# A change to a kernel

A Trainium2 kernel in raw Bass. Each change is traced through the code before it is run; then its result is given, and at the end why.

## The inputs

From the reference program:

~~~python
kernel_name = 'mk_gnn_preln_d2_gnn_r64_512ac5'
~~~

The reference program's inputs, by name, type and shape:

~~~text
x: float32 [100000, 128]
src: int32 [25000]
dst: int32 [25000]
edge_attr_128: float32 [25000, 128]
L0_gnn_msg_W1: float32 [384, 128]
L0_gnn_msg_b1: float32 [128]
L0_gnn_msg_W2: float32 [128, 128]
L0_gnn_msg_b2: float32 [128]
L0_gnn_upd_W1: float32 [256, 128]
L0_gnn_upd_b1: float32 [128]
L0_gnn_upd_W2: float32 [128, 128]
L0_gnn_upd_b2: float32 [128]
L0_gnn_ln_gamma: float32 [128]
L0_gnn_ln_beta: float32 [128]
L1_gnn_u: float32 [64, 128]
L1_gnn_W1a: float32 [256, 256]
L1_gnn_b1a: float32 [256]
L1_gnn_W1b: float32 [256, 128]
L1_gnn_b1b: float32 [128]
L1_gnn_W2a: float32 [384, 256]
L1_gnn_b2a: float32 [256]
L1_gnn_W2b: float32 [256, 128]
L1_gnn_b2b: float32 [128]
~~~

## The kernel

This version passes the check below. Parts that the changes do not touch are left out, as marked.

~~~python
from contextlib import ExitStack
import concourse.bass as bass
from concourse import mybir
F32 = mybir.dt.float32
BF16 = mybir.dt.bfloat16
I32 = mybir.dt.int32
ALU = mybir.AluOpType
ACT = mybir.ActivationFunctionType
P = 128
TILES = 4
GROUP = TILES * P
LN_EPS = 1e-5
NO_ROW = 1 << 20
class At:
    def __init__(self, turn, slot, per):
        self.turn, self.slot, self.per = turn, slot, per
# ... lines 17 to 22 left out
    def index(self):
# ... lines 24 to 27 left out
    def ring(self, n):
        return self.slot % n
    def uses(self, n, each=1):
        return self.turn * (self.per // n * each) + (self.slot // n + 1) * each
    def inside(self, groups):
        return not isinstance(self.turn, int) or 0 <= self.index < groups
    def quarter(self):
        return self.slot % 4, At(self.turn, self.slot // 4, self.per // 4)
def steps(eng, body, first, end, loop_turns, per):
    a, b = loop_turns
    if b > a:
        for i in range(first, a * per):
            body(At.number(i, per))
        with eng.Fori(a, b) as turn:
            for slot in range(per):
                body(At(turn, slot, per))
    for i in range(b * per if b > a else first, end):
        body(At.number(i, per))
def ring_landed(g, n, dmas=1):
    return g.uses(n, 16 * dmas)
def build(nc, x, edge_attr_T, src_cols, dst_cols, next_cols, dst_rows, prev_rows,
          bias_columns, bias_rows_f, free_rows, msg_W1, msg_W2, upd_W1, upd_W2, W1a, W1b, W2a, W2b, out):
    n_nodes, D = x.shape
    NG = -(-n_nodes // GROUP)
    EG = src_cols.shape[0]
    n_edges = EG * GROUP
    assert D == P and NG > 12 and EG >= 8
    x1_table = nc.dram_tensor("x1_scratch", [n_nodes + n_edges, D], F32, kind="Internal").ap()
    x1, x1_edge = x1_table[0:n_nodes, :], x1_table[n_nodes:n_nodes + n_edges, :]
    MAP_COLS = -(-n_nodes // P)
    row_map = nc.dram_tensor("row_map_scratch", [P * MAP_COLS, 1], I32, kind="Internal").ap()
    edge_row_d = nc.dram_tensor("edge_row_scratch", [EG, P, TILES], I32, kind="Internal").ap()
# ... lines 60 to 65 stand in the diff
    with ctx:
        def sb(name, shape, dt=F32):
            return ctx.enter_context(nc.sbuf_tensor(name, shape, dt))
        def sem(name):
            return ctx.enter_context(nc.semaphore(name))
        def sems(prefix, names):
            return {n: sem(f"{prefix}_{n}") for n in names.split()}
        def slot_sems(name, n):
            return [sem(f"{name}{k}") for k in range(n)]
        ident = sb("ident", [P, P])
        eps = sb("eps", [P, 1])
        free_b = sb("free_b", [P, 3, P])
        gamma_b, beta_b, b2b_b = (free_b[:, k, :] for k in range(3))
        msg_W1s = sb("msg_W1s", [P, 3, P])
        msg_W2s = sb("msg_W2s", [P, 1, P])
        upd_W1s = sb("upd_W1s", [P, 2, P])
        upd_W2s = sb("upd_W2s", [P, 1, P])
        W1as = sb("W1as", [P, 2, 2 * P])
        W1bs = sb("W1bs", [P, 2, P])
        W2as = sb("W2as", [P, 3, 2 * P])
        W2bs = sb("W2bs", [P, 2, P])
        cols = sb("cols", [P, 9])
        MSG_B1, MSG_B2, UPD_B1, B1A, B1B, B2A, GLOB = 0, 1, 2, 3, 5, 6, 8
        b2a_full = sb("b2a_full", [P, 2])
        ones3 = sb("ones3", [3, P], BF16)
        bias_f = sb("bias_f", [1, 2, P])
        bias_rest = sb("bias_rest", [1, 2, 2, P])
# ... lines 93 to 98 stand in the diff
        rowidx = sb("rowidx", [P, EG, TILES], I32)
        edge_row = sb("edge_row", [P, EG, TILES], I32)
        own_row = sb("own_row", [P, MAP_COLS], I32)
        ends = sb("ends", [1, 2, EG])
        carries = sb("carries", [1, EG + 1])
# ... lines 104 to 129 stand in the diff
        map_idx = [sb(f"map_idx_{k}", [P, TILES], I32) for k in range(2)]
        map_rows = [sb(f"map_rows_{k}", [P, TILES], I32) for k in range(2)]
        class Norms:
            def __init__(self, name):
                def two(what, *shape):
                    return [sb(f"{name}_{what}{k}", [P, 12, *shape]) for k in range(2)]
                self.stats = two("stats", 6)
                self.both, self.diff, self.sq = two("both"), two("diff"), two("sq")
                self.mean, self.sumsq, self.sd, self.rstd, self.shift = (
                    two("mean"), two("sumsq"), two("sd"), two("rstd"), two("shift"))
        node_norms, edge_norms = Norms("nn"), Norms("en")
        bank = [ctx.enter_context(nc.psum_tensor(f"bank{k}", big, F32)) for k in range(8)]
        hT_ps, v0_ps, v1_ps, o_ps, d_ps = bank[0:5]
        a_ps = bank[5:8]
        weights_in, bias_cols_in, edge_lists_in, bias_rows_in = map(
            sem, ("weights_in", "bias_cols_in", "edge_lists_in", "bias_rows_in"))
# ... lines 146 to 157 stand in the diff
        B = sems("b", "stats link var sd norms xsn xdn s_ps d_ps sT dT m_ps mT z_ps zT sum agg u_ps uT o_ps xb new")
        b_src_in, b_scattered, b_outidx_in = (slot_sems(f"b_{w}", 4) for w in ("src_in", "scattered", "outidx_in"))
        b_idx_in, b_xd_in, b_attr_in, b_same_in = (slot_sems(f"b_{w}_in", n) for w, n in (("idx", 4), ("xd", 4), ("attr", 2), ("same", 2)))
        N_WEIGHT_DMAS = 9
        N_COL_DMAS = 2
        MAP_TURNS = -(-EG // 4)
        A_STEPS = (-8, max(NG + 9, 4 * (EG + 2), 8 * MAP_TURNS + 2 * (EG + 1)))
        A_LOOP = (2, min((NG - 4) // 8, (EG - 2) // 2))
        SET_STEPS, SET_LOOP = (0, 8 * MAP_TURNS), (2, min(A_LOOP[1], (EG - 1) // 4))
        GET_STEPS, GET_LOOP = (8 * MAP_TURNS, A_STEPS[1]), (MAP_TURNS + 1, min(A_LOOP[1], MAP_TURNS + (EG - 1) // 4))
# ... lines 168 to 171 left out
        def first_phase_done(eng):
            eng.wait_ge(N["out"], NG)
            eng.wait_ge(A["new"], EG)
# ... lines 175 to 177 left out
        def wait_all(eng, pairs):
            for _, count_ in pairs:
                if not isinstance(count_, int):
                    eng.lower_val(count_)
            eng.wait_ge(ident_ready, 2)
            for semaphore, count_ in pairs:
                eng.wait_ge(semaphore, count_)
        NO_LOOP = (0, 0)
# ... lines 186 to 200 left out
        def idx_cols(t, g):
            return t[bass.ds(g.index, 1), :, :].rearrange("o p j -> (o p) j")
        block = ctx.enter_context(nc.Block())
        @block.sync
        def _(sp):
            def list_loads():
                sp.dma_start(cols[:, :], bias_columns).then_inc(bias_cols_in, 16)
# ... lines 208 to 212 left out
            def list_stores(i):
# ... lines 214 to 216 left out
                        sp.dma_start(bias_rows[k:k + 1, :, :], bias_parts[:, k, :, :]).then_inc(bias_rows_in, 16)
                if i == 0:
                    sp.wait_ge(L["idx"], 2)
                    sp.dma_start(rowidx_d.rearrange("g p j -> p g j"), rowidx[:, :, :]).then_inc(L["idx_out"], 16)
                    sp.wait_ge(L["same"], 1)
                    sp.dma_start(same_d, samer).then_inc(L["idx_out"], 16)
                    sp.wait_ge(map_own_ready, 2)
# ... lines 224 to 245 stand in the diff
                if g.inside(NG):
                    if (g + -4).inside(NG):
                        sp.wait_ge(N["xb"], (g + -4).done)
                        sp.wait_ge(N["xn"], (g + -4).done)
                    sp.dma_start(n_x[g.ring(4)][:, :], node_rows(x, g)).then_inc(n_x_in[g.ring(4)], 16)
                if isinstance(i.turn, int):
                    list_stores(i.index)
                q, e = i.quarter()
                f = e + 2
                if q == 0 and f.inside(EG):
                    r = f.ring(2)
                    if (f + -2).inside(EG):
                        sp.wait_ge(a_xs_in[r], ring_landed(f + -2, 2, TILES))
                        sp.wait_ge(a_xd_in[r], ring_landed(f + -2, 2, TILES))
                    sp.dma_start(srcidx[r][:, :], idx_cols(src_cols, f)).then_inc(a_idx_in[r], 16)
                    sp.dma_start(dstidx[r][:, :], idx_cols(dst_cols, f)).then_inc(a_idx_in[r], 16)
                f = e
                if q == 1 and f.inside(EG):
# ... lines 264 to 269 stand in the diff
                    sp.dma_start(edge_rows(x1_edge, f), tiles(a_new[0])).then_inc(a_stored[0], 16)
                f = e + 1
                if q == 3 and f.inside(EG):
                    r = f.ring(2)
                    if (f + -2).inside(EG):
                        sp.wait_ge(A["m_ps"], (f + -2).done)
                    sp.dma_start(a_attrT[r][:, :], edge_attr_T[:, bass.ds(f.index * GROUP, GROUP)]).then_inc(a_attr_in[r], 16)
                g = i + -3
                if g.inside(NG):
                    sp.wait_ge(N["x1"], g.done)
                    if last_group(g):
                        p = g + -1
                        sp.wait_ge(n_x1_stored[p.ring(8)], ring_landed(p, 8))
                    sp.dma_start(node_rows(x1, g), n_x1[g.ring(8)][:, :]).then_inc(n_x1_stored[g.ring(8)], 16)
                g = i + -8
                if g.inside(NG):
                    sp.wait_ge(N["out"], g.done)
                    if last_group(g):
                        p = g + -1
                        sp.wait_ge(n_out_stored[p.ring(2)], ring_landed(p, 2))
                    sp.dma_start(node_rows(out, g), n_out[g.ring(2)][:, :]).then_inc(n_out_stored[g.ring(2)], 16)
            def map_set_loads(m):
                r = m.ring(2)
                if (m + -2).inside(EG):
                    wait_all(sp, [(map_set[r], ring_landed(m + -2, 2, TILES))])
# ... lines 295 to 303 left out
            def map_get_step(i):
                step(i)
                m = map_group(i) + (1 - 4 * MAP_TURNS)
                if i.slot % 2 == 0 and m.inside(EG):
                    r = m.ring(2)
                    if (m + -2).inside(EG):
                        wait_all(sp, [(map_got[r], ring_landed(m + -2, 2, TILES))])
                    sp.dma_start(map_idx[r][:, :], idx_cols(src_cols, m)).then_inc(map_get_in[r], 16)
                m = map_group(i) + (-1 - 4 * MAP_TURNS)
                if i.slot % 2 == 0 and m.inside(EG):
                    r = m.ring(2)
                    wait_all(sp, [(map_got[r], ring_landed(m, 2, TILES))])
# ... lines 316 to 325 left out
            sp.wait_ge(L["rcount_out"], 16)
            def edge_step(i):
                g = i + 4
                if g.inside(EG):
                    r = g.ring(4)
                    if (g + -4).inside(EG):
                        sp.wait_ge(b_src_in[r], ring_landed(g + -4, 4, TILES))
                    sp.dma_start(srcidx[r][:, :], idx_cols(src_row_d, g)).then_inc(b_idx_in[r], 16)
                g = i + 3
                if g.inside(EG):
                    r = g.ring(4)
                    if (g + -4).inside(EG):
                        sp.wait_ge(B["xb"], (g + -4).done)
                        sp.wait_ge(B["xdn"], (g + -4).done)
                    sp.dma_start(tiles(b_xd[r]), edge_rows(x1_edge, g)).then_inc(b_xd_in[r], 16)
                g = i + 1
                if g.inside(EG):
                    r = g.ring(2)
                    if (g + -2).inside(EG):
                        wait_all(sp, [(B["m_ps"], (g + -2).done)])
                    sp.dma_start(b_attrT[r][:, :], edge_attr_T[:, bass.ds(g.index * GROUP, GROUP)]).then_inc(b_attr_in[r], 16)
                g = i
                if g.inside(EG):
# ... lines 349 to 354 left out
                    if (g + -4).inside(EG):
                        sp.wait_ge(b_scattered[r], ring_landed(g + -4, 4, TILES))
# ... lines 357 to 360 left out
        def _(pe):
            def transpose4(ps, src):
                for j in range(TILES):
                    last = pe.transpose(tile(ps, j), tile(src, j), ident[:, :])
                return last
            def product(ps, weights, h, parts):
                for k, (row, part) in enumerate(parts):
                    last = pe.matmul(ps[:, :], weights[:, row, h * P:(h + 1) * P], part[:, :],
                                     start=(k == 0), stop=(k == len(parts) - 1))
                return last
            def rows_product(ps, bias, parts, weights):
                if bias is not None:
                    pe.matmul(ps[:, :], ones3[:, :], bias_rows[:, bias, :], start=True, stop=False)
                for j in range(TILES):
                    for h, part in enumerate(parts):
                        last_of = h == len(parts) - 1
                        last = pe.matmul(tile(ps, j), tile(part, j), weights[:, h, :], start=(bias is None and h == 0),
                                         stop=(last_of and (bias is None or j == TILES - 1)))
                return last
            pe.wait_ge(ident_ready, 2)
            def step(i):
                q, e = i.quarter()
                g = i + -6
                if g.inside(NG):
                    pe.wait_ge(N["h1T"], g.done)
                    product(v0_ps, W2as, 0, [(0, n_h1T[g.ring(2)])]).then_inc(N["v0_ps"], 1)
# ... lines 387 to 395 stand in the diff
                if g.inside(NG):
                    pe.wait_ge(N["x1n"], g.done)
                    pe.wait_ge(N["hT"], (i + 0).done if i.inside(NG) else NG)
                    transpose4(hT_ps, n_x1n[g.ring(2)]).then_inc(N["h1T_ps"], 1)
                g = i
                if g.inside(NG):
                    pe.wait_ge(N["hT"], g.done)
                    if (g + -6).inside(NG):
                        pe.wait_ge(N["v0T"], (g + -6).done)
                    product(v0_ps, upd_W1s, 0, [(0, n_hT[g.ring(2)])]).then_inc(N["u_ps"], 1)
                g = i + -6
                if g.inside(NG):
                    if (g + -1).inside(NG):
                        pe.wait_ge(N["out"], (g + -1).done)
                    pe.wait_ge(N["v0T"], g.done)
                    pe.wait_ge(N["v1T"], g.done)
                    rows_product(o_ps, B2B, [n_v0T[g.ring(2)], n_v1T[g.ring(2)]], W2bs).then_inc(N["o_ps"], 1)
                f = e
                if q == 2 and f.inside(EG):
                    pe.wait_ge(A["sT"], f.done)
                    pe.wait_ge(A["dT"], f.done)
# ... lines 417 to 425 stand in the diff
                    if (i + -5).inside(NG):
                        pe.wait_ge(N["h1T"], (i + -5).done)
                    transpose4(hT_ps, n_xn[g.ring(4)]).then_inc(N["hT_ps"], 1)
                g = i
                if g.inside(NG):
                    if (g + -1).inside(NG):
                        pe.wait_ge(N["t"], (g + -1).done)
                    pe.wait_ge(N["uT"], g.done)
                    rows_product(d_ps, UPD_B2, [n_uT[g.ring(2)]], upd_W2s).then_inc(N["d_ps"], 1)
                f = e
# ... lines 436 to 442 stand in the diff
            steps(pe, step, A_STEPS[0], 0, NO_LOOP, 8)
            pe.wait_ge(weights_in, 16 * N_WEIGHT_DMAS)
            pe.wait_ge(bias_cols_in, 16 * N_COL_DMAS)
            for h in range(2):
# ... lines 447 to 456 stand in the diff
                g = i
                if g.inside(EG):
                    r = g.ring(2)
                    pe.wait_ge(B["sT"], g.done)
                    pe.wait_ge(b_attr_in[r], ring_landed(g, 2))
                    product(m_ps[0], W1as, 0, [(0, b_sT[r]), (1, b_attrT[r])])
                    product(m_ps[1], W1as, 1, [(0, b_sT[r]), (1, b_attrT[r])]).then_inc(B["m_ps"], 1)
                g = i + -1
                if g.inside(EG):
                    r = g.ring(2)
                    pe.wait_ge(B["dT"], g.done)
                    pe.wait_ge(B["agg"], g.done)
                    product(u_ps[0], W2as, 0, [(0, b_dT[r]), (1, b_agg[r])])
                    product(u_ps[1], W2as, 1, [(0, b_dT[r]), (1, b_agg[r])]).then_inc(B["u_ps"], 1)
                g = i
                if g.inside(EG):
                    r = g.ring(2)
                    pe.wait_ge(B["mT"], g.done)
                    product(z_ps, W1bs, 0, [(0, b_mT[0][r]), (1, b_mT[1][r])]).then_inc(B["z_ps"], 1)
                g = i + 1
                if g.inside(EG):
                    r = g.ring(2)
                    pe.wait_ge(B["xsn"], g.done)
                    transpose4(ta_ps, b_xsn[r]).then_inc(B["s_ps"], 1)
                    pe.wait_ge(B["xdn"], g.done)
                    transpose4(tb_ps, b_xdn[r]).then_inc(B["d_ps"], 1)
                g = i + -1
                if g.inside(EG):
                    r = g.ring(2)
                    if (g + -1).inside(EG):
                        pe.wait_ge(B["new"], (g + -1).done)
                    pe.wait_ge(B["uT"], g.done)
                    rows_product(d_ps, None, [b_uT[0][r], b_uT[1][r]], W2bs).then_inc(B["o_ps"], 1)
# ... lines 490 to 492 left out
        def _(act):
            def relu(out_, in_, bias=None):
                if bias is None:
                    return act.activation(out_[:, :], in_[:, :], ACT.Relu)
                return act.activation(out_[:, :], in_[:, :], ACT.Relu, bias=bias)
            def col(k):
                return cols[:, k:k + 1]
            def root(norms, r):
                return act.activation(norms.sd[r][:, :], norms.sumsq[r][:, :], ACT.Sqrt, bias=eps[:, :], scale=1.0 / D)
            def norm(norms, r, stream, dst, src):
                for j in range(TILES):
                    c = stream * TILES + j
                    last = act.activation(tile(dst, j), tile(src, j), ACT.Identity,
                                          bias=norms.shift[r][:, c:c + 1], scale=norms.rstd[r][:, c:c + 1])
# ... lines 507 to 513 left out
            def step(i):
                q, e = i.quarter()
                g = i + -6
                if g.inside(NG):
                    act.wait_ge(N["v0_ps"], g.done)
                    relu(n_v0T[g.ring(2)], v0_ps, b2a_full[:, 0:1]).then_inc(N["v0T"], 1)
                    act.wait_ge(N["v1_ps"], g.done)
                    relu(n_v1T[g.ring(2)], v1_ps, b2a_full[:, 1:2]).then_inc(N["v1T"], 1)
                f = e + -1
                if q == 1 and f.inside(EG):
                    act.wait_ge(A["u_ps"], f.done)
                    relu(a_uT[0], a_ps[2], col(UPD_B1)).then_inc(A["uT"], 1)
                g = i + -5
                if g.inside(NG):
                    act.wait_ge(N["h1T_ps"], g.done)
                    relu(n_h1T[g.ring(2)], hT_ps).then_inc(N["h1T"], 1)
                g = i
                if g.inside(NG):
                    act.wait_ge(N["u_ps"], g.done)
                    relu(n_uT[g.ring(2)], v0_ps, col(UPD_B1)).then_inc(N["uT"], 1)
                b = i + 1
                if b.inside(NG + 5):
                    act.wait_ge(N["norms"], b.done)
                g = i + -2
                if g.inside(NG):
                    if (g + -2).inside(NG):
                        act.wait_ge(N["scaled"], (g + -2).done)
                    norm(node_norms, b.ring(2), 1, n_that[g.ring(2)], n_t[g.ring(2)]).then_inc(N["that"], 1)
# ... lines 542 to 546 left out
                b = i + 2
                if b.inside(NG + 5):
                    act.wait_ge(N["var"], b.done)
                    root(node_norms, b.ring(2)).then_inc(N["sd"], 1)
                g = i + 1
                if g.inside(NG):
                    act.wait_ge(N["hT_ps"], g.done)
                    relu(n_hT[g.ring(2)], hT_ps).then_inc(N["hT"], 1)
# ... lines 555 to 566 stand in the diff
                    if (f + -1).inside(EG):
                        act.wait_ge(A["scaled"], (f + -1).done)
                    norm(edge_norms, e.ring(2), 2, a_that[0], a_t[0]).then_inc(A["that"], 1)
                b = e + 1
                if q == 3 and b.inside(EG + 2):
                    act.wait_ge(A["var"], b.done)
                    root(edge_norms, b.ring(2)).then_inc(A["sd"], 1)
                f = e
                if q == 1 and f.inside(EG):
                    act.wait_ge(A["s_ps"], f.done)
                    relu(a_sT[0], a_ps[0]).then_inc(A["sT"], 1)
                    act.wait_ge(A["d_ps"], f.done)
                    relu(a_dT[f.ring(2)], a_ps[1]).then_inc(A["dT"], 1)
            steps(act, step, A_STEPS[0], 0, NO_LOOP, 8)
            act.wait_ge(bias_cols_in, 16 * N_COL_DMAS)
            act.wait_ge(b2a_ready, 1)
            steps(act, step, 0, A_STEPS[1], A_LOOP, 8)
            def edge_step(i):
                ta_ps, tb_ps, z_ps, d_ps = bank[0:4]
                m_ps, u_ps = bank[4:6], bank[6:8]
                g = i
                if g.inside(EG):
                    r = g.ring(2)
                    act.wait_ge(B["m_ps"], g.done)
                    relu(b_mT[0][r], m_ps[0], col(B1A))
                    relu(b_mT[1][r], m_ps[1], col(B1A + 1)).then_inc(B["mT"], 1)
                g = i + -1
                if g.inside(EG):
                    r = g.ring(2)
                    act.wait_ge(B["u_ps"], g.done)
                    relu(b_uT[0][r], u_ps[0], b2a_full[:, 0:1])
                    relu(b_uT[1][r], u_ps[1], b2a_full[:, 1:2]).then_inc(B["uT"], 1)
                g = i
                if g.inside(EG):
                    r = g.ring(2)
                    act.wait_ge(B["z_ps"], g.done)
                    if (g + -2).inside(EG):
                        act.wait_ge(B["sum"], (g + -2).done)
                    act.activation(b_zT[r][:, :], z_ps[:, :], ACT.Identity, bias=col(B1B)).then_inc(B["zT"], 1)
                g = i + 2
                if g.inside(EG):
                    act.wait_ge(B["var"], g.done)
                    root(edge_norms, g.ring(2)).then_inc(B["sd"], 1)
                g = i + 1
                if g.inside(EG):
                    r = g.ring(2)
                    act.wait_ge(B["s_ps"], g.done)
                    relu(b_sT[r], ta_ps).then_inc(B["sT"], 1)
                    act.wait_ge(B["d_ps"], g.done)
                    relu(b_dT[r], tb_ps).then_inc(B["dT"], 1)
# ... lines 617 to 619 left out
        def _(dve):
            def stats(norms, r, stream, src):
# ... lines 622 to 624 left out
            def variances(norms, r, link, n):
                s = norms.stats[r]
                dve.tensor_tensor(norms.both[r][:, :], s[:, :, 2], s[:, :, 5], ALU.add)
                dve.tensor_tensor(norms.diff[r][:, :], s[:, :, 1], s[:, :, 4], ALU.subtract).then_inc(link, 1)
                dve.wait_ge(link, 3 * n - 2)
                dve.scalar_tensor_tensor(out=norms.mean[r][:, :], in0=norms.diff[r][:, :], scalar=-0.5, in1=s[:, :, 1],
                                         op0=ALU.mult, op1=ALU.add)
                dve.scalar_tensor_tensor(out=norms.sq[r][:, :], in0=norms.diff[r][:, :], scalar=D / 4.0,
                                         in1=norms.diff[r][:, :], op0=ALU.mult, op1=ALU.mult).then_inc(link, 1)
                dve.wait_ge(link, 3 * n - 1)
                return dve.tensor_tensor(norms.sumsq[r][:, :], norms.sq[r][:, :], norms.both[r][:, :], ALU.add)
            def invert(norms, r, link, n):
                dve.reciprocal(norms.rstd[r][:, :], norms.sd[r][:, :]).then_inc(link, 1)
                dve.wait_ge(link, 3 * n)
                return dve.scalar_tensor_tensor(out=norms.shift[r][:, :], in0=norms.mean[r][:, :], scalar=-1.0,
                                                in1=norms.rstd[r][:, :], op0=ALU.mult, op1=ALU.mult)
            def norm(norms, r, stream, dst, src):
                for j in range(TILES):
                    c = stream * TILES + j
                    last = dve.tensor_scalar(tile(dst, j), tile(src, j), norms.mean[r][:, c:c + 1],
                                             norms.rstd[r][:, c:c + 1], ALU.subtract, ALU.mult)
                return last
            for norms in (node_norms, edge_norms):
                for r in range(2):
                    dve.memset(norms.stats[r][:, :, :], 0.0).then_inc(norms_clear, 1)
            dve.memset(eps[:, :], LN_EPS)
            dve.memset(ones3[:, :], 1.0)
            dve.memset(ones_r, 1.0)
            dve.memset(carries[:, :], 0.0)
            dve.memset(zeros_r, 0.0).then_inc(const_ready, 1)
            dve.wait_ge(const_ready, 1)
# ... lines 656 to 675 stand in the diff
                b = i + 1
                if b.inside(NG + 5):
                    dve.wait_ge(N["sd"], b.done)
                    invert(node_norms, b.ring(2), N["link"], b.done).then_inc(N["norms"], 1)
                g = i + 1
                if g.inside(NG):
                    norm(node_norms, b.ring(2), 0, n_xn[g.ring(4)], n_x[g.ring(4)]).then_inc(N["xn"], 1)
                if q == 0 and e.inside(EG + 2):
                    dve.wait_ge(A["sd"], e.done)
                    invert(edge_norms, e.ring(2), A["link"], e.done).then_inc(A["norms"], 1)
                if q == 1 and e.inside(EG):
                    if (e + -1).inside(EG):
                        dve.wait_ge(A["s_ps"], (e + -1).done)
                    norm(edge_norms, e.ring(2), 0, a_xsn[0], a_xs[e.ring(2)]).then_inc(A["xsn"], 1)
                    norm(edge_norms, e.ring(2), 1, a_xdn[e.ring(2)], a_xd[e.ring(2)]).then_inc(A["xdn"], 1)
                g = i + -7
                if g.inside(NG):
                    dve.wait_ge(N["o_ps"], g.done)
                    if (g + -2).inside(NG):
                        dve.wait_ge(n_out_stored[g.ring(2)], ring_landed(g + -2, 2))
                    dve.tensor_tensor(n_out[g.ring(2)][:, :], o_ps[:, :], n_x1[g.ring(8)][:, :], ALU.add
                                      ).then_inc(N["out"], 1)
                g = i + -1
                if g.inside(NG):
                    dve.wait_ge(N["d_ps"], g.done)
                    if (g + -2).inside(NG):
                        dve.wait_ge(N["that"], (g + -2).done)
                    dve.scalar_tensor_tensor(out=n_t[g.ring(2)][:, :], in0=n_xn[g.ring(4)][:, :], scalar=0.0,
                                             in1=d_ps[:, :], op0=ALU.max, op1=ALU.add).then_inc(N["t"], 1)
# ... lines 705 to 716 stand in the diff
                g, last = b, None
                if g.inside(NG):
                    dve.wait_ge(n_x_in[g.ring(4)], ring_landed(g, 4))
                    last = stats(node_norms, r, 0, n_x[g.ring(4)])
                g = i + -3
                if g.inside(NG):
                    dve.wait_ge(N["x1"], g.done)
                    last = stats(node_norms, r, 2, n_x1[g.ring(8)])
                g = i + -1
                if g.inside(NG):
                    dve.wait_ge(N["t"], g.done)
                    last = stats(node_norms, r, 1, n_t[g.ring(2)])
                if b.inside(NG + 5):
                    last.then_inc(N["stats"], 1)
                    dve.wait_ge(N["stats"], b.done)
                    variances(node_norms, r, N["link"], b.done).then_inc(N["var"], 1)
                eb = e + 1
                if q == 2 and eb.inside(EG):
                    dve.wait_ge(a_xs_in[eb.ring(2)], ring_landed(eb, 2, TILES))
                    stats(edge_norms, eb.ring(2), 0, a_xs[eb.ring(2)])
                    dve.wait_ge(a_xd_in[eb.ring(2)], ring_landed(eb, 2, TILES))
                    stats(edge_norms, eb.ring(2), 1, a_xd[eb.ring(2)]).then_inc(A["stats"], 1)
                f = e + -1
                if q == 3 and f.inside(EG):
                    dve.wait_ge(A["o_ps"], f.done)
                    dve.scalar_tensor_tensor(out=a_t[0][:, :], in0=a_xdn[f.ring(2)][:, :], scalar=0.0,
                                             in1=a_ps[2][:, :], op0=ALU.max, op1=ALU.add).then_inc(A["t"], 1)
                if q == 3 and eb.inside(EG + 2):
                    if f.inside(EG):
                        dve.wait_ge(A["t"], f.done)
                        stats(edge_norms, eb.ring(2), 2, a_t[0]).then_inc(A["t_stats"], 1)
                        dve.wait_ge(A["t_stats"], f.done)
                    if eb.inside(EG):
                        dve.wait_ge(A["stats"], eb.done)
                    variances(edge_norms, eb.ring(2), A["link"], eb.done).then_inc(A["var"], 1)
                g = i
                if g.inside(NG):
                    if (g + -4).inside(NG):
                        dve.wait_ge(N["x1"], (g + -4).done)
                    dve.tensor_tensor(tiles(n_xb[g.ring(4)]), tiles(n_x[g.ring(4)]), beta_b.unsqueeze(1).broadcast_to([P, TILES, P]),
                                      ALU.add).then_inc(N["xb"], 1)
                if isinstance(i.turn, int):
                    edge_counts(i.index)
            steps(dve, step, A_STEPS[0], -2, NO_LOOP, 8)
# ... lines 761 to 765 left out
            for k in range(3):
                for b in range(2):
                    dve.tensor_copy(wide(k)[:, b, :, :],
                                    rests[k][:, b, :].unsqueeze(1).broadcast_to([1, TILES, P])).then_inc(bias_chain, 1)
                n += 2
                dve.wait_ge(bias_chain, n)
                if k < 2:
                    dve.tensor_tensor(rests[k + 1], rests[k], wide(k)[:, :, 0, :], ALU.subtract).then_inc(bias_chain, 1)
                    n += 1
                    dve.wait_ge(bias_chain, n)
            steps(dve, step, -2, 0, NO_LOOP, 8)
            dve.wait_ge(glob_ready, 1)
            dve.tensor_tensor(b2a_full[:, :], bank[7][:, 0:2], cols[:, B2A:B2A + 2], ALU.add).then_inc(b2a_ready, 1)
            dve.wait_ge(edge_lists_in, 64)
            dve.tensor_tensor(samec[:, :, :], dstc[:, :, :], nextc[:, :, :], ALU.is_equal).then_inc(L["idx"], 1)
            dve.wait_ge(L["idx"], 1)
# ... lines 782 to 787 stand in the diff
                d_ps = bank[3]
                g = i + -1
                if g.inside(EG):
                    r = g.ring(2)
                    dve.wait_ge(b_same_in[r], ring_landed(g, 2, 2))
                    dve.wait_ge(B["zT"], g.done)
                    before = 0.0
                    if (g + -1).inside(EG):
                        dve.wait_ge(B["sum"], (g + -1).done)
                        before = b_sum[1 - r][:, GROUP - 1:GROUP]
                    dve.tensor_tensor_scan(b_sum[r][:, :], b_same[r][:, :], b_zT[r][:, :], before, ALU.mult, ALU.add
                                           ).then_inc(B["sum"], 1)
                    dve.wait_ge(B["sum"], g.done)
                    dve.tensor_tensor(b_agg[r][:, :], b_sum[r][:, :], b_rcount[r][:, :], ALU.mult).then_inc(B["agg"], 1)
                g = i + 1
                if g.inside(EG):
                    dve.wait_ge(B["sd"], g.done)
                    r = g.ring(2)
                    invert(edge_norms, r, B["link"], g.done).then_inc(B["norms"], 1)
                    norm(edge_norms, r, 0, b_xsn[r], b_xs[g.ring(4)]).then_inc(B["xsn"], 1)
                    norm(edge_norms, r, 1, b_xdn[r], b_xd[g.ring(4)]).then_inc(B["xdn"], 1)
                g = i + 2
                if g.inside(EG):
                    r = g.ring(2)
                    dve.wait_ge(b_src_in[g.ring(4)], ring_landed(g, 4, TILES))
                    stats(edge_norms, r, 0, b_xs[g.ring(4)])
                    dve.wait_ge(b_xd_in[g.ring(4)], ring_landed(g, 4))
                    stats(edge_norms, r, 1, b_xd[g.ring(4)]).then_inc(B["stats"], 1)
                    dve.wait_ge(B["stats"], g.done)
                    variances(edge_norms, r, B["link"], g.done).then_inc(B["var"], 1)
                g = i + -2
                if g.inside(EG):
                    dve.wait_ge(B["o_ps"], g.done)
                    dve.wait_ge(B["xb"], g.done)
                    if (g + -4).inside(EG):
                        dve.wait_ge(b_scattered[g.ring(4)], ring_landed(g + -4, 4, TILES))
                    dve.tensor_tensor(b_new[g.ring(4)][:, :], d_ps[:, :], b_xb[g.ring(4)][:, :], ALU.add
                                      ).then_inc(B["new"], 1)
# ... lines 826 to 828 left out
        def _(pool):
            pool.memset(ident[:, :], 0.0).then_inc(ident_ready, 1)
# ... lines 831 to 847 left out
            def step(i):
                q, e = i.quarter()
                g = i + -2
                if g.inside(NG):
                    s = g.ring(2)
                    pool.wait_ge(N["that"], g.done)
                    over_tiles(n_scaled[s], n_that[s], gamma_b, ALU.mult).then_inc(N["scaled"], 1)
                    pool.wait_ge(N["scaled"], g.done)
                    if (g + -8).inside(NG):
                        pool.wait_ge(N["out"], (g + -8).done)
                        pool.wait_ge(n_x1_stored[g.ring(8)], ring_landed(g + -8, 8))
                    pool.wait_ge(N["xb"], g.done)
# ... lines 860 to 863 left out
                if f.inside(EG):
                    first = q in (1, 3)
                    if first:
                        waits = [(a_idx_in[r], ring_landed(f, 2, 2))]
                        if (f + -2).inside(EG):
                            waits.append((A["xsn" if q == 1 else "xdn"], (f + -2).done))
                            if q == 3:
                                waits.append((A["xb"], (f + -2).done))
# ... lines 872 to 877 left out
                if q == 2 and e.inside(EG):
                    pool.wait_ge(a_xd_in[e.ring(2)], ring_landed(e, 2, TILES))
                    if (e + -2).inside(EG):
                        pool.wait_ge(A["new"], (e + -2).done)
                    over_tiles(a_xb[e.ring(2)], a_xd[e.ring(2)], beta_b, ALU.add).then_inc(A["xb"], 1)
# ... lines 883 to 887 left out
                    over_tiles(a_scaled[0], a_that[0], gamma_b, ALU.mult).then_inc(A["scaled"], 1)
# ... lines 889 to 941 left out
                    over_tiles(b_xb[r], b_xd[r], b2b_b, ALU.add).then_inc(B["xb"], 1)
# ... lines 943 to 985 left out
~~~

## The check

Each version is built for the chip and then run in the instruction-level simulator with its race detector on. The run must end, and the outputs must be finite and agree with the reference within bounds. A version can fail by a data race, a semaphore race, a deadlock, NaN or inf, wrong values, a read of memory that it has not written, or a refusal by the build. The simulator fills memory that was never written with NaN and refuses most reads of bytes that still belong to an earlier tile.

## Change 1, to the kernel above

~~~diff
--- before.py
+++ after.py
@@ -60,6 +60,7 @@
     src_row_d = nc.dram_tensor("src_row_scratch", [EG, P, TILES], I32, kind="Internal").ap()
     same_d = nc.dram_tensor("same_scratch", [EG, GROUP], F32, kind="Internal").ap()
     rcount_d = nc.dram_tensor("rcount_scratch", [EG, GROUP], F32, kind="Internal").ap()
+    counts_d = nc.dram_tensor("counts_scratch", [2, EG, GROUP], BF16, kind="Internal").ap()
     rowidx_d = nc.dram_tensor("rowidx_scratch", [EG, P, TILES], I32, kind="Internal").ap()
     carry_d = nc.dram_tensor("carry_scratch", [3, EG + 1], F32, kind="Internal").ap()
     ctx = ExitStack()
@@ -93,6 +94,11 @@
         bias_parts = sb("bias_parts", [1, 3, 2, GROUP], BF16)
         bias_rows = sb("bias_rows", [3, 2, GROUP], BF16)
         UPD_B2, B2B = 0, 1
+        msg_W2T = sb("msg_W2T", [P, P])
+        msg_upd_W = sb("msg_upd_W", [P, 1, P])
+        msg_upd_f = sb("msg_upd_f", [1, 3, P])
+        msg_upd_parts = sb("msg_upd_parts", [1, 3, P], BF16)
+        msg_upd_rows = sb("msg_upd_rows", [6, P], BF16)
         dstc = sb("dstc", [P, EG, TILES], I32)
         nextc = sb("nextc", [P, EG, TILES], I32)
         samec = sb("samec", [P, EG, TILES])
@@ -104,26 +110,28 @@
         carry_in = sb("carry_in", [EG, 1])
         big = [P, GROUP]
         n_taken = [0]
-        room = [sb(f"room{k}", big) for k in range(64)]
+        room = [sb(f"room{k}", big) for k in range(63)]
         def take(n):
             n_taken[0] += n
             return room[n_taken[0] - n:n_taken[0]]
         dstr, prevr = (sb(w, [EG, GROUP], I32)[:, :] for w in ("dstr", "prevr"))
         samer, ones_r, zeros_r, count, through, count2, count3, rcount = (
             sb(w, [EG, GROUP])[:, :] for w in ("samer", "ones_r", "zeros_r", "count", "through", "count2", "count3", "rcount"))
+        counts_hi, counts_lo = (sb(w, [EG, GROUP], BF16)[:, :] for w in ("counts_hi", "counts_lo"))
         n_x, n_xn, n_x1 = take(4), take(4), take(8)
         n_out, n_x1n = take(2), take(2)
         n_t, n_that, n_scaled, n_xb = take(2), take(2), take(2), take(4)
         n_hT, n_uT, n_h1T, n_v0T, n_v1T = take(2), take(2), take(2), take(2), take(2)
         a_xs, a_xd, a_xsn, a_xdn, a_xb = take(2), take(2), take(1), take(2), take(2)
         a_attrT, a_sT, a_dT = take(2), take(1), take(2)
-        a_mT, a_zT, a_sum, a_uT = take(1), take(1), take(2), take(1)
+        a_mT, a_sum, a_uT = take(1), take(2), take(1)
         a_t, a_that, a_scaled, a_new, a_same = take(1), take(1), take(1), take(1), take(1)
         n_taken[0] = 0
         b_xs, b_xd, b_xb, b_new = take(4), take(4), take(4), take(4)
         b_xsn, b_xdn, b_attrT, b_sT, b_dT = take(2), take(2), take(2), take(2), take(2)
         b_mT, b_uT = [take(2), take(2)], [take(2), take(2)]
         b_zT, b_sum, b_agg, b_same, b_rcount = take(2), take(2), take(2), take(2), take(2)
+        a_counts = sb("a_counts", [6, GROUP], BF16)
         srcidx = [sb(f"srcidx_{k}", [P, TILES], I32) for k in range(4)]
         dstidx = [sb(f"dstidx_{k}", [P, TILES], I32) for k in range(2)]
         outidx = [sb(f"outidx_{k}", [P, TILES], I32) for k in range(4)]
@@ -146,12 +154,14 @@
         ident_ready, const_ready, bias_chain, glob_ready, b2a_ready, norms_clear = map(
             sem, ("ident_ready", "const_ready", "bias_chain", "glob_ready", "b2a_ready", "norms_clear"))
         L = sems("lists", "idx idx_out same count ends_out ends_in carry carry_out carry_in rcount rcount_out")
+        W = sems("folded", "pe dve rows_in")
         N = sems("n", "stats link var sd norms xn hT_ps hT u_ps uT d_ps t that scaled xb x1 "
                       "x1n h1T_ps h1T v0_ps v1_ps v0T v1T o_ps out")
         n_x_in, n_x1_stored, n_out_stored = slot_sems("n_x_in", 4), slot_sems("n_x1_stored", 8), slot_sems("n_out_stored", 2)
-        A = sems("a", "stats t_stats link var sd norms xsn xdn s_ps d_ps sT dT m_ps mT z_ps zT sum u_ps uT o_ps xb t that scaled new")
+        A = sems("a", "stats t_stats link var sd norms xsn xdn s_ps d_ps sT dT m_ps mT sum u_ps uT o_ps xb t that scaled new")
         a_idx_in, a_xs_in, a_xd_in, a_attr_in = (slot_sems(f"a_{w}_in", 2) for w in ("idx", "xs", "xd", "attr"))
         a_same_in, a_stored = slot_sems("a_same_in", 1), slot_sems("a_stored", 1)
+        a_counts_in = sem("a_counts_in")
         map_own_ready, map_own_in = sem("map_own_ready"), sem("map_own_in")
         map_set_in, map_set, map_get_in, map_got, map_stored = (
             slot_sems(f"map_{w}", 2) for w in ("set_in", "set", "get_in", "got", "stored"))
@@ -224,22 +234,27 @@
                     sp.dma_start(row_map.rearrange("(p c) o -> p (c o)", p=P), own_row[:, :]).then_inc(map_own_in, 16)
                     sp.dma_start(edge_row_d.rearrange("g p j -> p g j"), edge_row[:, :, :]).then_inc(L["idx_out"], 16)
                     sp.wait_ge(L["idx_out"], 48)
-                if i == 2:
                     sp.wait_ge(L["count"], 2)
                     sp.dma_start(carry_d[0:1, 0:EG].rearrange("o g -> g o"), count[:, GROUP - 1:GROUP]).then_inc(L["ends_out"], 16)
                     sp.dma_start(carry_d[1:2, 0:EG].rearrange("o g -> g o"), through[:, GROUP - 1:GROUP]).then_inc(L["ends_out"], 16)
-                if i == 3:
                     sp.wait_ge(L["ends_out"], 32)
                     sp.dma_start(ends[:, 0, :], carry_d[0:1, 0:EG]).then_inc(L["ends_in"], 16)
                     sp.dma_start(ends[:, 1, :], carry_d[1:2, 0:EG]).then_inc(L["ends_in"], 16)
-                if i == 6:
+                if i == 2:
                     sp.wait_ge(L["carry"], 2)
                     sp.dma_start(carry_d[2:3, :], carries[:, :]).then_inc(L["carry_out"], 16)
-                if i == 7:
                     sp.wait_ge(L["carry_out"], 16)
                     sp.dma_start(carry_in[:, :], carry_d[2:3, 0:EG].rearrange("o g -> g o")).then_inc(L["carry_in"], 16)
-                if i == 10:
+                    sp.wait_ge(W["dve"], 8)
+                    for k in range(6):
+                        sp.dma_start(msg_upd_rows[k:k + 1, :], msg_upd_parts[:, k % 3, :]).then_inc(W["rows_in"], 16)
+                if i == 4:
                     sp.wait_ge(L["rcount"], 3)
+                    sp.dma_start(counts_d[0], counts_hi).then_inc(L["idx_out"], 16)
+                    sp.dma_start(counts_d[1], counts_lo).then_inc(L["idx_out"], 16)
+                    sp.wait_ge(L["idx_out"], 80)
+                if i == 6:
+                    sp.wait_ge(L["rcount"], 5)
                     sp.dma_start(rcount_d, rcount).then_inc(L["rcount_out"], 16)
             def step(i):
                 g = i + 3
@@ -264,6 +279,13 @@
                     if (f + -1).inside(EG):
                         sp.wait_ge(A["sum"], (f + -1).done)
                     sp.dma_start(a_same[0][:, :], list_row(same_d, f)).then_inc(a_same_in[0], 16)
+                f = e + -1
+                if q == 0 and f.inside(EG):
+                    if (f + -1).inside(EG):
+                        sp.wait_ge(A["u_ps"], (f + -1).done)
+                    for part in range(2):
+                        sp.dma_start(a_counts[3 * part:3 * part + 3, :],
+                                     counts_d[part][bass.ds(f.index, 1), :].broadcast_to([3, GROUP])).then_inc(a_counts_in, 16)
                 f = e + -2
                 if q == 2 and f.inside(EG):
                     sp.wait_ge(A["new"], f.done)
@@ -387,9 +409,18 @@
                     product(v1_ps, W2as, 1, [(0, n_h1T[g.ring(2)])]).then_inc(N["v1_ps"], 1)
                 f = e + -1
                 if q == 1 and f.inside(EG):
+                    if isinstance(f.turn, int) and f.index == 0:
+                        pe.wait_ge(W["dve"], 3)
+                        pe.wait_ge(W["rows_in"], 96)
                     pe.wait_ge(A["sum"], f.done)
-                    product(a_ps[2], upd_W1s, 0, [(0, a_dT[f.ring(2)]), (1, a_sum[f.ring(2)])]).then_inc(A["u_ps"], 1)
-                if q == 2 and f.inside(EG):
+                    pe.wait_ge(a_counts_in, ring_landed(f, 1, 2))
+                    if (f + -1).inside(EG):
+                        pe.wait_ge(A["t"], (f + -1).done)
+                    pe.matmul(a_ps[2][:, :], msg_upd_rows[:, :], a_counts[:, :], start=True, stop=False)
+                    pe.matmul(a_ps[2][:, :], upd_W1s[:, 0, :], a_dT[f.ring(2)][:, :], start=False, stop=False)
+                    pe.matmul(a_ps[2][:, :], msg_upd_W[:, 0, :], a_sum[f.ring(2)][:, :], start=False, stop=True
+                              ).then_inc(A["u_ps"], 1)
+                if q == 3 and f.inside(EG):
                     pe.wait_ge(A["uT"], f.done)
                     rows_product(a_ps[2], UPD_B2, [a_uT[0]], upd_W2s).then_inc(A["o_ps"], 1)
                 g = i + -5
@@ -417,9 +448,6 @@
                     pe.wait_ge(a_attr_in[f.ring(2)], ring_landed(f, 2))
                     product(a_ps[0], msg_W1s, 0, [(0, a_sT[0]), (1, a_dT[f.ring(2)]), (2, a_attrT[f.ring(2)])]
                             ).then_inc(A["m_ps"], 1)
-                if q == 3 and f.inside(EG):
-                    pe.wait_ge(A["mT"], f.done)
-                    product(a_ps[1], msg_W2s, 0, [(0, a_mT[0])]).then_inc(A["z_ps"], 1)
                 g = i + 1
                 if g.inside(NG):
                     pe.wait_ge(N["xn"], g.done)
@@ -436,7 +464,7 @@
                 if q == 1 and f.inside(EG):
                     pe.wait_ge(A["xsn"], f.done)
                     if (f + -1).inside(EG):
-                        pe.wait_ge(A["zT"], (f + -1).done)
+                        pe.wait_ge(A["mT"], (f + -1).done)
                     transpose4(a_ps[0], a_xsn[0]).then_inc(A["s_ps"], 1)
                     pe.wait_ge(A["xdn"], f.done)
                     transpose4(a_ps[1], a_xdn[f.ring(2)]).then_inc(A["d_ps"], 1)
@@ -447,10 +475,16 @@
                 last = pe.matmul(bank[7][:, h:h + 1], W2as[:, 2, h * P:(h + 1) * P], cols[:, GLOB:GLOB + 1],
                                  start=True, stop=True)
             last.then_inc(glob_ready, 1)
+            pe.transpose(bank[7][:, P:2 * P], msg_W2s[:, 0, :], ident[:, :]).then_inc(W["pe"], 1)
             pe.wait_ge(const_ready, 1)
             pe.wait_ge(bias_rows_in, 48)
             pe.wait_ge(b2a_ready, 1)
-            steps(pe, step, 0, A_STEPS[1], A_LOOP, 8)
+            steps(pe, step, 0, 1, NO_LOOP, 8)
+            pe.wait_ge(W["dve"], 1)
+            pe.matmul(bank[7][:, 2 * P:3 * P], msg_W2T[:, :], upd_W1s[:, 1, :], start=True, stop=True)
+            pe.matmul(bank[7][0:1, 3 * P:4 * P], cols[:, MSG_B2:MSG_B2 + 1], upd_W1s[:, 1, :], start=True, stop=True
+                      ).then_inc(W["pe"], 1)
+            steps(pe, step, 1, A_STEPS[1], A_LOOP, 8)
             def edge_step(i):
                 ta_ps, tb_ps, z_ps, d_ps = bank[0:4]
                 m_ps, u_ps = bank[4:6], bank[6:8]
@@ -555,12 +589,9 @@
                 f = e
                 if q == 2 and f.inside(EG):
                     act.wait_ge(A["m_ps"], f.done)
-                    relu(a_mT[0], a_ps[0], col(MSG_B1)).then_inc(A["mT"], 1)
-                if q == 3 and f.inside(EG):
-                    act.wait_ge(A["z_ps"], f.done)
                     if (f + -1).inside(EG):
                         act.wait_ge(A["sum"], (f + -1).done)
-                    act.activation(a_zT[0][:, :], a_ps[1][:, :], ACT.Identity, bias=col(MSG_B2)).then_inc(A["zT"], 1)
+                    relu(a_mT[0], a_ps[0], col(MSG_B1)).then_inc(A["mT"], 1)
                 f = e + -2
                 if q == 0 and f.inside(EG):
                     act.wait_ge(A["norms"], e.done)
@@ -656,20 +687,31 @@
             dve.wait_ge(norms_clear, 4)
             def edge_counts(i):
                 if i == 1:
-                    dve.wait_ge(L["same"], 1)
-                    dve.tensor_tensor_scan(count, samer, ones_r, 0.0, ALU.mult, ALU.add).then_inc(L["count"], 1)
-                    dve.tensor_tensor_scan(through, samer, zeros_r, 1.0, ALU.mult, ALU.add).then_inc(L["count"], 1)
-                if i == 5:
                     dve.wait_ge(L["ends_in"], 32)
                     dve.tensor_tensor_scan(carries[:, 1:EG + 1], ends[:, 1, :], ends[:, 0, :], 0.0, ALU.mult, ALU.add
                                            ).then_inc(L["carry"], 2)
-                if i == 9:
+                    dve.wait_ge(W["pe"], 2)
+                    dve.tensor_copy(msg_upd_W[:, 0, :], bank[7][:, 2 * P:3 * P]).then_inc(W["dve"], 1)
+                    dve.tensor_copy(msg_upd_f[:, 0, :], bank[7][0:1, 3 * P:4 * P]).then_inc(W["dve"], 1)
+                    dve.wait_ge(W["dve"], 3)
+                    for k in range(3):
+                        dve.tensor_copy(msg_upd_parts[:, k, :], msg_upd_f[:, k, :]).then_inc(W["dve"], 1)
+                        if k < 2:
+                            dve.wait_ge(W["dve"], 2 * k + 4)
+                            dve.tensor_tensor(msg_upd_f[:, k + 1, :], msg_upd_f[:, k, :], msg_upd_parts[:, k, :],
+                                              ALU.subtract).then_inc(W["dve"], 1)
+                            dve.wait_ge(W["dve"], 2 * k + 5)
+                if i == 3:
                     dve.wait_ge(L["carry_in"], 16)
                     dve.scalar_tensor_tensor(out=count2, in0=through, scalar=carry_in[:, 0:1], in1=count,
                                              op0=ALU.mult, op1=ALU.add).then_inc(L["rcount"], 1)
                     dve.wait_ge(L["rcount"], 1)
+                    dve.tensor_copy(counts_hi, count2).then_inc(L["rcount"], 1)
+                    dve.wait_ge(L["rcount"], 2)
+                    dve.tensor_tensor(counts_lo, count2, counts_hi, ALU.subtract).then_inc(L["rcount"], 1)
+                if i == 5:
                     dve.tensor_scalar(count3, count2, 1.0, None, ALU.max).then_inc(L["rcount"], 1)
-                    dve.wait_ge(L["rcount"], 2)
+                    dve.wait_ge(L["rcount"], 4)
                     dve.reciprocal(rcount, count3).then_inc(L["rcount"], 1)
             def step(i):
                 q, e = i.quarter()
@@ -705,12 +747,12 @@
                 f = e + -1
                 if q == 0 and f.inside(EG):
                     dve.wait_ge(a_same_in[0], ring_landed(f, 1))
-                    dve.wait_ge(A["zT"], f.done)
+                    dve.wait_ge(A["mT"], f.done)
                     before = 0.0
                     if (f + -1).inside(EG):
                         dve.wait_ge(A["sum"], (f + -1).done)
                         before = a_sum[(f + -1).ring(2)][:, GROUP - 1:GROUP]
-                    dve.tensor_tensor_scan(a_sum[f.ring(2)][:, :], a_same[0][:, :], a_zT[0][:, :], before,
+                    dve.tensor_tensor_scan(a_sum[f.ring(2)][:, :], a_same[0][:, :], a_mT[0][:, :], before,
                                            ALU.mult, ALU.add).then_inc(A["sum"], 1)
                 b = i + 2
                 r = b.ring(2)
@@ -782,6 +824,11 @@
             dve.scalar_tensor_tensor(out=rowidx[:, :, :], in0=samec[:, :, :], scalar=float(NO_ROW), in1=dstc[:, :, :],
                                      op0=ALU.mult, op1=ALU.add).then_inc(L["idx"], 1)
             dve.tensor_tensor(samer, dstr, prevr, ALU.is_equal).then_inc(L["same"], 1)
+            dve.wait_ge(L["same"], 1)
+            dve.tensor_tensor_scan(count, samer, ones_r, 0.0, ALU.mult, ALU.add).then_inc(L["count"], 1)
+            dve.tensor_tensor_scan(through, samer, zeros_r, 1.0, ALU.mult, ALU.add).then_inc(L["count"], 1)
+            dve.wait_ge(W["pe"], 1)
+            dve.tensor_copy(msg_W2T[:, :], bank[7][:, P:2 * P]).then_inc(W["dve"], 1)
             dve.wait_ge(weights_in, 16 * N_WEIGHT_DMAS)
             steps(dve, step, 0, A_STEPS[1], A_LOOP, 8)
             def edge_step(i):
~~~

### Trace

1. Hunks in order.
 - DRAM `counts_d` [2, EG, GROUP] bf16.
 - SBUF `msg_W2T`, `msg_upd_W`, `msg_upd_f`, `msg_upd_parts`, `msg_upd_rows`.
 - `room` 64 to 63, `a_zT` dropped; `counts_hi`, `counts_lo`, `a_counts` added.
 - Semaphores `W` (pe, dve, rows_in) and `a_counts_in` added; A's `z_ps`, `zT` dropped.
 - Sync: list stores move to steps 0, 2, 4, 6; six row DMAs; `a_counts` loads at q 0.
 - PE: u product becomes three matmuls into `a_ps[2]`; o_ps moves to q 3; z product removed; transposes wait on `mT`; fold matmuls use bank 7.
 - ACT: `mT` waits on `sum`; z activation removed.
 - DVE: counts earlier, fold copies, bf16 splits; the scan reads `a_mT`.

2. Room. Node streams take 4+4+8+2+2+2+2+2+4+10 = 40. Edge streams take 9+5, then mT 1, sum 2, uT 1, then 5: total 63, matching `range(63)`. Phase B takes 16+10+8+10 = 44. New tensors add 6656 bytes per partition and the removed room gives back 2048. The whole total depends on EG and left-out lines. Semaphores grow by two.

3. Algebra. z = W2.T m + b2 and u takes U.T z, so the stationary operand must be W2·U. `matmul(.., msg_W2T, upd_W1s[:, 1, :])` gives msg_W2T.T U = W2 U. The row matmul gives b2.T U in [1, P]. Rows 0-2 and 3-5 both hold the three bf16 parts; `a_counts` rows 0-2 hold hi and 3-5 lo. The product is (hi+lo)·(p0+p1+p2), so the running count multiplies the bias. `count2` restarts on the same flags as the sum. The values agree.

4. Count of `W["dve"]`: msg_W2T 1, msg_upd_W 2, msg_upd_f 3, then part0 4, f1 5, part1 6, f2 7, part2 8. Waits for k=0 are 4 and 5, for k=1 they are 6 and 7. Sync waits 8 and adds 6·16 = 96 to rows_in; PE waits 96. `L["rcount"]`: count2 1, hi 2, lo 3, count3 4, rcount 5; waits 1, 2, 4 on DVE and 3, 5 on sync. `L["idx_out"]` reaches 48, then 80. All agree.

5. Could the moved list stores deadlock? Sync step 0 needs count 2, made before DVE step 0. DVE `edge_counts(1)` needs ends_in 32 from sync step 0 and `W["pe"]` 2, issued after PE step 0, which needs only `W["dve"]` 1 and step 0 work. Sync step 2 needs DVE through step 1; x group 3, the last that DVE step 1 reads, was loaded at sync step 0. Sync step 4 needs DVE step 3, whose x group 5 was issued at sync step 2 before `list_stores`. No cycle appears there.

6. `a_counts`: loads for f=0 are issued at sync step 4, after idx_out 80. PE reads at step 5 with `ring_landed(f, 1, 2)` = 32, for f=1 at step 9 with 64, and in general 32(f+1). Overwriting waits on `A["u_ps"]` for f-1, and PE reached that after both earlier DMAs landed. For the last f the sync step 4f+4 precedes PE step 4f+5. The `isinstance(f.turn, int)` test holds at step 5, since the runtime loop starts at turn 2.

7. `a_ps[2]` is bank 7. u for f at step 4f+5 waits `A["t"]` of f-1, whose read of the bank is at DVE step 4f+3. o_ps at 4f+7 waits uT. `a_uT[0]` is rewritten only after u_ps of f, which PE issues after o_ps of f-1. This closes.

8. Waits removed with z. `a_mT[0]` is rewritten at q 2 after `A["sum"]` of f-1, its only reader. `a_ps[0]` is refilled after mT of f-1. `a_ps[1]` was read by the dT relu, earlier on ACT's strict FIFO than mT. `a_sum` ring 2: DVE waited o_ps of f-2, thus u_ps of f-2, before sum of f. `a_dT` of f+2 waits d_ps, issued after u of f. Each line is ordered.

9. Operands: the new matmuls read SBUF and write PSUM; K=6 bf16 operands both start at partition 0; fp32 and bf16 in one group already occur in `rows_product`, and each matmul converts its own operands before fp32 accumulation. DVE copies from PSUM into bf16 and fp32 SBUF are legal.

10. Bank 7 in the prologue. PE runs two glob matmuls into columns 0 and 1, then `last.then_inc(glob_ready, 1)`. The next PE instruction is `pe.transpose(bank[7][:, P:2 * P], ...)`, with no wait in between. On DVE, `dve.wait_ge(glob_ready, 1)` is followed by `dve.tensor_tensor(b2a_full[:, :], bank[7][:, 0:2], ...)`. Does anything order the read with the transpose? `pe.wait_ge(b2a_ready, 1)` stands after the transpose, with const_ready and bias_rows_in. DVE waits `W["pe"]` 1 only later, before the msg_W2T copy. So neither precedes the other.

11. The bytes differ: columns 0-1 against 128-255. The Trainium skill's PSUM page says that a TensorE write and a VectorE read in one bank and 32-partition quadrant collide even at disjoint columns, and asks for guarding by bank. Both accesses cover all four quadrants. If DVE already stands at the glob_ready wait, its read starts as the transpose runs; if DVE is late, they merely happen not to meet. Before the change PE did nothing more to bank 7 after the two glob matmuls until after b2a_ready, so the exposure is new.

12. Other fold accesses: the matmuls into columns 256-511 wait `W["dve"]` 1, so the msg_W2T read is finished; DVE reads them after `W["pe"]` 2; PE's step 5 write waits `W["dve"]` 3. Those are guarded.

13. Counts, values and later buffers hold. The one unguarded pair is the transpose into bank 7 against the b2a read of the same bank. Its actual overlap depends on how late DVE reaches glob_ready, which leaves room for a pass; the forecast is a PSUM bank conflict reported as a data race.

Verdict before the run: it fails with a data race (chance of passing: 42 in 100).

### Result

The version failed with a data race.

~~~text
PsumBankConflict: PSUM bank conflict (core 0): DVE READ(bank7) and the earlier PE WRITE(bank7) both use PSUM bank 7, partitions 0-31, and nothing orders them: the earlier instruction is PE instruction #7 and engine DVE is only synchronized with PE instructions through #6.
Prior Instruction I-1673 :  PE Matmult out=[dt.float32@bank7_set+128:[[512, 128], [1, 128]]] in=[dt.float32@ident_set:[[128, 128], [1, 128]], dt.float32@msg_W2s_set:[[128, 128], [1, 128]]] start_tensor_calc=True stop_tensor_calc=True is_transpose=True tile_size=(128, 128) tile_position=(0, 0)  update:S[folded_pe]++1
Current Instruction I-5229 : DVE TensorTensor wait:S[glob_ready]>=1 out=[dt.float32@b2a_full_set:[[2, 128], [1, 2]]] in=[dt.float32@bank7_set:[[512, 128], [1, 2]], dt.float32@cols_set+6:[[9, 128], [1, 2]]] op=AluOpType.add  update:S[b2a_ready]++1
~~~

## Trying a fix

Steps 10 and 11 found it: the unordered PE write, instruction #7, is the W2 transpose; DVE's `b2a_full` read is synchronized only through #6, the last `glob_ready` matmul. The repair must put `b2a_ready` before the transpose; steps 7 and 12 cover the other printed bank 7 pairs.

~~~diff
--- before.py
+++ after.py
@@ -476,8 +476,8 @@
                                  start=True, stop=True)
             last.then_inc(glob_ready, 1)
+            pe.wait_ge(b2a_ready, 1)
             pe.transpose(bank[7][:, P:2 * P], msg_W2s[:, 0, :], ident[:, :]).then_inc(W["pe"], 1)
             pe.wait_ge(const_ready, 1)
             pe.wait_ge(bias_rows_in, 48)
-            pe.wait_ge(b2a_ready, 1)
             steps(pe, step, 0, 1, NO_LOOP, 8)
             pe.wait_ge(W["dve"], 1)
~~~

`b2a_ready` rises when the DVE read completes, so the transpose follows it. DVE reaches that add before it waits for `W["pe"]`, and the PE wait stands ahead of `bias_rows_in`, so no cycle arises. Counts and space stay the same. A second fault may have been hidden in the moved list stores or the fold, since the run stopped early; the traced orders make that the smaller risk. Chance of passing: 85 in 100.

The patched version passed the check.

The pass confirms that the conflict is gone, and the check finds no second fault; the patched version was not run on a chip. The patch cures the fault by moving one wait. The try's "must" is too strong: by the printed lines a transpose into `bank[6]`, which PE first writes in step 1, after its wait for `W["dve"]` 1, would avoid the pair as well; that was not tried. "cover the other printed bank 7 pairs" is too wide: the edge phase also uses `bank[6:8]` as `u_ps`. There PE waits for `B["uT"]` before the next `u_ps` product, so the printed lines show nothing further to mend.

## Why change 1 failed

The rule that decides is the Trainium skill's PSUM page: two engines on one bank and quadrant, with nothing to order them, can collide even at disjoint columns. Before the change, `pe.wait_ge(b2a_ready, 1)` stood ahead of PE's next write to bank 7 after the two matmuls. A run on a chip can go wrong: if the accesses overlap, that page gives `PSUM_COLLISION` and status 1004, and says that colliding readers mostly get wrong data. Whether they overlap there was not run.

The trace in hindsight. The forecast was right, by the real cause. Step 10 decided it by placing the transpose between the `glob_ready` increment and the `b2a_ready` wait; step 11 added the bank rule.

Step 13 is false in "leaves room for a pass": the message objects that "nothing orders them", so the missing order is enough and no measured overlap is needed. Late timing could only spare a chip.

The recounts hold: 40 + 23 = 63 rooms, 6656 new bytes, `W["dve"]` 8, `rows_in` 96, `L["rcount"]` 5, `L["idx_out"]` 80, two more semaphores. Step 2 left the space total open on left-out lines; the patched version, which changes no allocation, passed, so the total fits.

To carry over. When a change adds an access to a PSUM bank that another engine also uses, check that waits order the two accesses wherever they share a 32-partition quadrant of that bank, even where the columns are disjoint.
